# A change to a kernel

A Trainium2 kernel in raw Bass. Each change is traced through the code before it is run; then its result is given, and at the end why.

## The inputs

The reference program's inputs, by name, type and shape:

~~~text
x: float32 [4, 256, 128]
ctx_768: float32 [4, 256, 96]
mask_BxS2_bk0: bool [4, 256]
g_xattn: float32 [1]
g_ffn: float32 [1]
L0_xattn_ln_x_g: float32 [96]
L0_xattn_ln_x_b: float32 [96]
L0_xattn_ln_l_g: float32 [128]
L0_xattn_ln_l_b: float32 [128]
L0_xattn_qn_g: float32 [64]
L0_xattn_kn_g: float32 [64]
L0_xattn_Wq: float32 [128, 128]
L0_xattn_Wkv: float32 [256, 96]
L0_xattn_Wlkv: float32 [256, 128]
L0_xattn_Wo: float32 [128, 128]
L0_xattn_bo: float32 [128]
L0_ffn_expert_sel: float32 [32, 128]
L0_ffn_keys: float32 [32, 128, 64]
L0_ffn_values: float32 [32, 64, 128]
~~~

## The kernel

This version passes the check below. Parts that the changes do not touch are left out, as marked.

~~~python
from contextlib import ExitStack
import numpy as np
import concourse.bass as bass
from concourse import mybir
P = 128
ALU = mybir.AluOpType
ACT = mybir.ActivationFunctionType
F32 = mybir.dt.float32
F32R = mybir.dt.float32r
BF16 = mybir.dt.bfloat16
U8 = mybir.dt.uint8
B, S, D, DC = 4, 256, 128, 96
HEADS, DH = 2, 64
E, F = 32, 64
TOP = 4
SH = 97
EC = E * F // P
NT = B * S // P
BT = S // P
KT = 2 * BT
HALF = 2
HB = B // HALF
HT = NT // HALF
HN = HT * P
G = 6
GR = G - HEADS
NR = KT * HEADS + BT * HEADS
LN_EPS = 1e-5
RMS_EPS = 1e-8
BIG = 2.0 ** 100
# ... lines 31 to 36 stand in the diff
V_LG, V_LB, V_CG, V_CB, V_QG, V_KG, V_GX, V_GF = range(8)
A_COLS = A_VEC + 8
B_WO, B_SEL = 0, HEADS * WOA
# ... lines 40 to 79 stand in the diff
        def sb(name, shape, dt=F32):
            return ctx.enter_context(nc.sbuf_tensor(name, shape, dt))
        def sem(name):
            return ctx.enter_context(nc.semaphore(name))
        x = sb("x", [P, NT, D])
        cx = sb("cx", [P, NT, DC])
        wa = sb("wa", [P, A_COLS])
        wb = sb("wb", [P, B_COLS])
        mask_u8 = sb("mask_u8", [P, B, S], U8)
        keys = sb("keys", [P, EC * P])
        values = sb("values", [P, EC * P])
        ident = sb("ident", [P, P])
        ident_b = sb("ident_b", [P, P], BF16)
        expand = sb("expand", [3 * E, EC * P], BF16)
        shift_l = sb("shift_l", [SH, B, KT * P], BF16)
        shift_r = sb("shift_r", [SH, B, S], BF16)
        mask_b = sb("mask_b", [P, B, KT * P], BF16)
        k_hi, k_lo = sb("k_hi", [P, EC * P], F32R), sb("k_lo", [P, EC * P], F32R)
        v_hi, v_lo = sb("v_hi", [P, EC * P], F32R), sb("v_lo", [P, EC * P], F32R)
        sel_hi, sel_lo = sb("sel_hi", [P, E], F32R), sb("sel_lo", [P, E], F32R)
        tanh_g = sb("tanh_g", [P, 2])
        bn_in = sb("bn_in", [P, HALF, 2 * HT, 6])
        mv_in = sb("mv_in", [P, HALF, 2 * HT, 2])
        var_in = sb("var_in", [P, HALF, 2 * HT])
# ... lines 104 to 110 stand in the diff
        sq = sb("sq", [P, B, NR, DH])
        ss = sb("ss", [P, B, NR])
        ms = sb("ms", [P, B, NR])
        ln_qk = sb("ln_qk", [P, HALF, HB * NR])
        rs_qk = sb("rs_qk", [P, HALF, 4, HB * NR])
        qk = sq
        kT_hi, kT_lo = sb("kT_hi", [P, B, KT * P], F32R), sb("kT_lo", [P, B, KT * P], F32R)
        qT_hi, qT_lo = sb("qT_hi", [P, B, S], F32R), sb("qT_lo", [P, B, S], F32R)
        gq = sb("gq", [P, 1])
        junk = sb("junk", [P, 2, KT * P], BF16)
        mx = sb("mx", [P, B, BT, HEADS])
        shift_c = sb("shift_c", [P, B, BT, SH], BF16)
        prob = sb("prob", [P, 2, KT, S])
        oT = sb("oT", [DH + 1, 2, HEADS, S])
        rsum = sb("rsum", [P, NT, HEADS])
        rsum_g = sb("rsum_g", [P, NT, HEADS])
        x_mid0 = sb("x_mid0", [P, NT, D])
        x_mid = sb("x_mid", [P, NT, D])
# ... lines 129 to 133 left out
        xm = xn
        xm_hi, xm_lo = sb("xm_hi", [P, HALF, HN], F32R), sb("xm_lo", [P, HALF, HN], F32R)
        logit = sb("logit", [P, NT, E + 8])
# ... lines 137 to 152 stand in the diff
        H_BANK, G_BANK, ACC_BANK = (0, 1), 2, (3, 7)
        in_x = [sem(f"in_x{h}") for h in range(HALF)]
        in_cx = [sem(f"in_cx{h}") for h in range(HALF)]
        in_wa, in_wb, in_mask = sem("in_wa"), sem("in_wb"), sem("in_mask")
        in_keys, in_values = sem("in_keys"), sem("in_values")
        out_done = sem("out_done")
# ... lines 159 to 167 stand in the diff
        ms_ready, qk_ready = sem("ms_ready"), sem("qk_ready")
        qk_lo_ready = sem("qk_lo_ready")
        max_taken, mx_ready, shift_set = sem("max_taken"), sem("mx_ready"), sem("shift_set")
        mid_ready, var_mid_ready, xm_ready, xm_lo_ready = sem("mid_ready"), sem("var_mid_ready"), sem("xm_ready"), sem("xm_lo_ready")
# ... lines 172 to 177 stand in the diff
        prob_ready, oT_ready = sem("prob_ready"), sem("oT_ready")
        xm_hi_ready, exp_ready, gateT_ready = sem("xm_hi_ready"), sem("exp_ready"), sem("gateT_ready")
        relu_ready, yT_ready = sem("relu_ready"), sem("yT_ready")
        inT_done, proj_done, qkT_done = sem("inT_done"), sem("proj_done"), sem("qkT_done")
        max_done, mxT_done, score_done = sem("max_done"), sem("mxT_done"), sem("score_done")
        attend_done, out_done_pe, xmT_done = sem("attend_done"), sem("out_done_pe"), sem("xmT_done")
        logit_done, gateT_done = sem("logit_done"), sem("gateT_done")
        up_done, spread_done, down_done, resT_done = sem("up_done"), sem("spread_done"), sem("down_done"), sem("resT_done")
        def vec(v):
            return wa[:, A_VEC + v:A_VEC + v + 1]
        block = ctx.enter_context(nc.Block())
        @block.sync
        def _(sp):
            for h in range(HALF):
                t = slice(HT * h, HT * h + HT)
                sp.dma_start(x[:, t, :], x_in[:, t, :]).then_inc(in_x[h], 16)
                sp.dma_start(cx[:, t, :], ctx_in[:, t, :]).then_inc(in_cx[h], 16)
                if h == 0:
                    sp.dma_start(wa[:, :], wa_in).then_inc(in_wa, 16)
                    sp.dma_start(mask_u8[:, :, :].rearrange("p b s -> p (b s)"),
                                 mask_in.to_broadcast([P, B * S])).then_inc(in_mask, 16)
            sp.dma_start(wb[:, :], wb_in).then_inc(in_wb, 16)
            sp.dma_start(keys[:, :], keys_in).then_inc(in_keys, 16)
            sp.dma_start(values[:, :], values_in).then_inc(in_values, 16)
            for h in range(HALF):
                t = slice(HT * h, HT * h + HT)
# ... lines 204 to 207 left out
        def _(pool):
            pool.memset(ident[:, :], 0.0).then_inc(ident_zero, 1)
            pool.wait_ge(ident_zero, 1)
            pool.affine_select(out=ident[:, :], in_=ident[:, :], compare_op=ALU.not_equal, fill=1.0, base=0,
# ... lines 212 to 218 stand in the diff
            pool.memset(shift_c[:, :, :, 32:SH:64], 1.0).then_inc(shift_ready, 1)
            pool.memset(ident_b[:, :], 0.0).then_inc(ident_zero, 1)
            pool.wait_ge(ident_zero, 2)
            pool.affine_select(out=ident_b[:, :], in_=ident_b[:, :], compare_op=ALU.not_equal, fill=1.0, base=0,
# ... lines 223 to 261 stand in the diff
            def then(ins):
                steps[0] += 1
                ins.then_inc(dve_step, 1)
                dve.wait_ge(dve_step, steps[0])
            def newton(y, v, w):
# ... lines 267 to 273 stand in the diff
                dve.wait_ge(in_cx[h], 16)
                for j in range(HT):
                    last = dve.bn_stats(bn_in[:, h, HT + j, :], cx[:, HT * h + j, :])
                then(last)
                for j in range(2 * HT):
                    last = dve.bn_aggr(mv_in[:, h, j, :], bn_in[:, h, j, :])
                then(last)
# ... lines 281 to 286 stand in the diff
                for j in range(HT):
                    last = dve.tensor_scalar(xn[:, HT * h + j, :], x[:, HT * h + j, :], mv_in[:, h, j, 0:1],
                                             rs_in[:, h, 3, j:j + 1], ALU.subtract, ALU.mult)
                    last = dve.tensor_scalar(cn[:, HT * h + j, :], cx[:, HT * h + j, :], mv_in[:, h, HT + j, 0:1],
                                             rs_in[:, h, 3, HT + j:HT + j + 1], ALU.subtract, ALU.mult)
                    last.then_inc(xn_ready, 1)
                if h == 0:
# ... lines 294 to 310 stand in the diff
                dve.tensor_scalar(ms[:, bb, :], ss[:, bb, :], 1.0 / DH, RMS_EPS * RMS_EPS, ALU.mult, ALU.max).then_inc(ms_ready, 1)
                dve.wait_ge(ms_ready, h + 1)
                dve.wait_ge(y0_qk, h + 1)
                newton(rs_qk[:, h, 0, :], ms[:, bb, :].rearrange("p b r -> p (b r)"), rs_qk[:, h, :, :])
                for b in range(HB * h, HB * h + HB):
                    r0 = NR * (b - HB * h)
                    for lo, hi, src, n in ((0, KT * HEADS, proj[:, b, :, 2:4, 0:DH], KT),
                                           (KT * HEADS, NR, proj[:, b, BT:, 0:2, 0:DH], BT)):
                        r = rs_qk[:, h, 3, r0 + lo:r0 + hi].rearrange("p (t a) -> p t a", t=n).unsqueeze(3)
                        dve.tensor_tensor(qk[:, b, lo:hi, :].rearrange("p (t a) d -> p t a d", t=n), src,
                                          r.to_broadcast([P, n, HEADS, DH]), ALU.mult).then_inc(qk_ready, 1)
            def turn_qk(h):
                for b in range(HB * h, HB * h + HB):
                    dve.wait_ge(qk_hi_ready, 2 * b + 1)
                    dve.scalar_tensor_tensor(kT_lo[:, b, :], bank[4 * h + 2 * (b % HB)][:, :], vec(V_KG),
                                             kT_hi[:, b, :].bitcast(F32), ALU.mult, ALU.subtract).then_inc(qk_lo_ready, 1)
# ... lines 327 to 342 stand in the diff
                dve.tensor_scalar(shift_c[:, bb, :, 0:SH:DH], mx[:, bb, :, :], -1.0, None, ALU.mult).then_inc(mx_ready, 1)
            def turn_max(h):
                for b in range(HB * h, HB * h + HB):
                    dve.wait_ge(mxT_done, b + 1)
                    dve.tensor_copy(shift_r[:, b, :], bank[4 * h + b % HB][0:SH, :].bitcast(BF16)[:, 0:S]).then_inc(shift_set, 1)
            def out_proj(b):
# ... lines 349 to 364 stand in the diff
                    last = dve.bn_stats(bn_mid[:, h, j, :], x_mid[:, HT * h + j, :])
                then(last)
                for j in range(HT):
                    last = dve.bn_aggr(mv_mid[:, h, j, :], bn_mid[:, h, j, :])
                then(last)
                dve.tensor_scalar(var_mid[:, h, :], mv_mid[:, h, :, 1], LN_EPS, None, ALU.add).then_inc(var_mid_ready, 1)
# ... lines 371 to 373 left out
                for j in range(HT):
                    dve.tensor_scalar(xm[:, HT * h + j, :], x_mid[:, HT * h + j, :], mv_mid[:, h, j, 0:1],
                                      rs_mid[:, h, 3, j:j + 1], ALU.subtract, ALU.mult).then_inc(xm_ready, 1)
                if h == 0:
                    dve.wait_ge(in_wb, 16)
                    dve.tensor_copy(sel_hi[:, :], wb[:, B_SEL:B_SEL + E]).then_inc(sel_ready, 1)
                    dve.wait_ge(sel_ready, 1)
                    dve.tensor_tensor(sel_lo[:, :], wb[:, B_SEL:B_SEL + E], sel_hi[:, :].bitcast(F32),
                                      ALU.subtract).then_inc(sel_ready, 1)
            def turn_mid(h):
                dve.wait_ge(xm_hi_ready, h + 1)
                dve.tensor_tensor(xm_lo[:, h, :], bank[4 * h + 2][:, :], xm_hi[:, h, :].bitcast(F32),
                                  ALU.subtract).then_inc(xm_lo_ready, 1)
            def select(h):
                t = slice(HT * h, HT * h + HT)
# ... lines 389 to 392 left out
                dve.tensor_scalar(logit[:, t, 0:E], bank[4 * h + 3][:, 0:HT * E].rearrange("p (t e) -> p t e", t=HT),
                                  SATURATED, None, ALU.min).then_inc(logit_ready, 1)
                dve.wait_ge(logit_ready, h + 1)
                for j in tiles:
                    last = dve.max(top[:, j, :], logit[:, j, 0:E])
                then(last)
                then(dve.tensor_copy(want[:, t, 0:TOP], top[:, t, 0:TOP]))
                for j in tiles:
                    last = dve.match_replace(left[:, j, :], want[:, j, :], logit[:, j, :], SENTINEL)
                dve.wait_ge(exp_ready, h + 1)
                then(dve.tensor_scalar(one_e[:, t, :], exp_l[:, t, :], 1.0, None, ALU.add))
# ... lines 404 to 424 stand in the diff
                dve.wait_ge(resT_done, h + 1)
# ... lines 426 to 432 stand in the diff
                if stage in run:
                    run[stage](at)
        @block.scalar
        def _(act):
            steps = [0]
            def start_rsqrt(y0, ln, v, ready):
                steps[0] += 1
# ... lines 440 to 446 stand in the diff
                    act.preload_act_table_set("natural_log_exp_and_others")
                act.wait_ge(var_ready, h + 1)
                start_rsqrt(rs_in[:, h, 0, :], ln_in[:, h, :], var_in[:, h, :], y0_in)
            def turn_in(h):
                for b in range(HB * h, HB * h + HB):
                    bk = bank[4 * h + b % HB]
# ... lines 453 to 470 stand in the diff
                start_rsqrt(rs_qk[:, h, 0, :], ln_qk[:, h, :], ms[:, bb, :].rearrange("p b r -> p (b r)"), y0_qk)
            def turn_qk(h):
                if h == 0:
                    act.wait_ge(gq_ready, 1)
                for b in range(HB * h, HB * h + HB):
                    act.wait_ge(qkT_done, 2 * b + 1)
                    act.activation(kT_hi[:, b, :], bank[4 * h + 2 * (b % HB)][:, :], ACT.Copy, scale=vec(V_KG)).then_inc(qk_hi_ready, 1)
                    act.wait_ge(qkT_done, 2 * b + 2)
                    act.activation(qT_hi[:, b, :], bank[4 * h + 2 * (b % HB) + 1][:, 0:S], ACT.Copy, scale=gq[:, :]).then_inc(qk_hi_ready, 1)
            def weights(b, a):
                h, n = b // HB, HEADS * b + a
                for i in range(2):
# ... lines 483 to 485 left out
                    act.activation(prob[:, n % 2, 2 * i:2 * i + 2, :], bank[4 * h + 2 + i][:, :].rearrange("p (t s) -> p t s", t=2),
                                   ACT.Exp).then_inc(prob_ready, 1)
            def attend(b, a):
                h, n = b // HB, HEADS * b + a
                act.wait_ge(attend_done, n + 1)
                if b >= 2:
                    act.wait_ge(out_done_pe, BT * (b - 1))
                act.activation(oT[:, b % 2, a, :], bank[4 * h + a][0:DH + 1, 0:S], ACT.Copy).then_inc(oT_ready, 1)
            def norm_mid(h):
                act.wait_ge(var_mid_ready, h + 1)
                start_rsqrt(rs_mid[:, h, 0, :], ln_mid[:, h, :], var_mid[:, h, :], y0_mid)
            def turn_mid(h):
                act.wait_ge(xmT_done, h + 1)
# ... lines 499 to 504 stand in the diff
                act.wait_ge(gateT_done, h + 1)
                act.activation(gateT[:, h, :], bank[4 * h][0:3 * E, :].bitcast(BF16)[:, 0:HN], ACT.Copy).then_inc(gateT_ready, 1)
            def up(h, c):
                n = EC * h + c
                act.wait_ge(up_done, n + 1)
# ... lines 510 to 519 stand in the diff
            for stage, at in SCHEDULE:
                if stage in run:
                    run[stage](at)
        @block.tensor
        def _(pe):
# ... lines 525 to 529 left out
            def turn_in(h):
                if h == 0:
                    pe.wait_ge(ident_ready, 1)
                for b in range(HB * h, HB * h + HB):
                    bk = bank[4 * h + b % HB]
                    pe.wait_ge(xn_ready, BT * (b + 1))
                    for t in range(BT):
                        pe.transpose(bk[:, P * t:P * t + P], xn[:, BT * b + t, :], ident[:, :])
# ... lines 538 to 564 stand in the diff
                    pe.wait_ge(qk_ready, 2 * (b + 1))
                    for kind, tiles, first in ((0, KT, 0), (1, BT, KT)):
                        bk = bank[4 * h + 2 * (b % HB) + kind]
                        for t in range(tiles):
# ... lines 569 to 585 stand in the diff
                pe.wait_ge(mx_ready, h + 1)
                for b in range(HB * h, HB * h + HB):
                    bk = bank[4 * h + b % HB][0:SH, :].bitcast(BF16)
                    for t in range(BT):
                        last = pe.transpose(bk[:, P * t:P * t + P], shift_c[:, b, t, :], ident_b[:, :])
                    last.then_inc(mxT_done, 1)
# ... lines 592 to 598 stand in the diff
                for i in range(2):
                    bk = bank[4 * h + 2 + i]
                    if (b % HB, a) != (0, 0):
                        pe.wait_ge(prob_ready, 2 * (n - 1) + i + 1)
                    for t in range(2 * i, 2 * i + 2):
                        o = bk[:, S * (t % 2):S * (t % 2) + S]
                        keys_t = slice(P * t, P * t + P)
                        pe.matmul(o, shift_l[DH * a:DH * a + 33, b, keys_t], shift_r[DH * a:DH * a + 33, b, :], start=True, stop=False)
                        last = product(o, (kT_hi[rows, b, keys_t], kT_lo[rows, b, keys_t]),
                                       (qT_hi[rows, b, :], qT_lo[rows, b, :]), False, True)
                    last.then_inc(score_done, 1)
            def attend(b, a):
                h, n = b // HB, HEADS * b + a
                if n == 0:
                    pe.wait_ge(ones_ready, B)
                if b % HB:
                    pe.wait_ge(mid_ready, BT * b)
                pe.wait_ge(prob_ready, 2 * n + 2)
                for t in range(KT):
                    last = pe.matmul(bank[4 * h + a][0:DH + 1, 0:S], proj[:, b, t, 4 + a, :], prob[:, n % 2, t, :],
                                     start=(t == 0), stop=(t == KT - 1))
                last.then_inc(attend_done, 1)
            def out_proj(b):
# ... lines 622 to 624 left out
                pe.wait_ge(oT_ready, HEADS * (b + 1))
# ... lines 626 to 630 left out
            def turn_mid(h):
                pe.wait_ge(prob_ready, 2 * HEADS * HB * (h + 1))
                for j in range(HT * h, HT * h + HT):
                    pe.wait_ge(xm_ready, j + 1)
                    t = j - HT * h
                    last = pe.transpose(bank[4 * h + 2][:, P * t:P * t + P], xm[:, j, :], ident[:, :])
                last.then_inc(xmT_done, 1)
            def select(h):
# ... lines 639 to 642 left out
                for t in range(HT):
                    tt = slice(P * t, P * t + P)
                    last = product(bank[4 * h + 3][:, E * t:E * t + E], (xm_hi[:, h, tt], xm_lo[:, h, tt]),
                                   (sel_hi[:, :], sel_lo[:, :]), True, True)
                last.then_inc(logit_done, 1)
            def turn_gates(h):
                pe.wait_ge(gates_ready, h + 1)
                bk = bank[4 * h][0:3 * E, :].bitcast(BF16)
                for t in range(HT):
                    src = gate_p[:, HT * h + t, :, :].rearrange("p i e -> p (i e)")
                    last = pe.transpose(bk[:, P * t:P * t + P], src, ident_b[:, :])
                last.then_inc(gateT_done, 1)
            def up(h, c):
# ... lines 656 to 662 stand in the diff
                if n >= 2:
                    pe.wait_ge(relu_ready, n - 1)
                product(bank[H_BANK[n % 2]][:, :], (k_hi[:, cc], k_lo[:, cc]), (xm_hi[:, h, :], xm_lo[:, h, :]),
                        True, True).then_inc(up_done, 1)
                if n >= 1:
                    pe.wait_ge(hid_ready, n)
                pe.matmul(bank[G_BANK][:, :], expand[:, cc], gateT[:, h, :], start=True, stop=True).then_inc(spread_done, 1)
            def down(h, c):
# ... lines 671 to 681 stand in the diff
                for t in range(HT):
                    last = pe.transpose(bank[ACC_BANK[h]][:, P * t:P * t + P], yT[:, h, P * t:P * t + P], ident[:, :])
                last.then_inc(resT_done, 1)
            run = {"turn_in": turn_in, "project": project, "turn_qk": turn_qk, "row_max": row_max, "turn_max": turn_max,
                   "weights": lambda at: weights(*at), "attend": lambda at: attend(*at), "out_proj": out_proj,
                   "turn_mid": turn_mid, "select": select, "turn_gates": turn_gates,
                   "up": lambda at: up(*at), "down": lambda at: down(*at), "finish": finish}
            for stage, at in SCHEDULE:
                if stage in run:
                    run[stage](at)
def kernel(**inputs):
# ... lines 693 to 696 left out
    def tiles(t):
        return np.ascontiguousarray(t.reshape(NT, P, t.shape[-1]).transpose(1, 0, 2))
    wa = np.zeros((P, A_COLS), f32)
    wa[:, 0:P] = a["L0_xattn_Wq"].T
    wa[:, P:A_CTX] = a["L0_xattn_Wlkv"].T
    wa[0:DC, A_CTX:A_VEC] = a["L0_xattn_Wkv"].T
    wa[:, A_VEC + V_LG] = a["L0_xattn_ln_l_g"]
# ... lines 704 to 732 left out
~~~

## The check

Each version is built for the chip and then run in the instruction-level simulator with its race detector on. The run must end, and the outputs must be finite and agree with the reference within bounds. A version can fail by a data race, a semaphore race, a deadlock, NaN or inf, wrong values, a read of memory that it has not written, or a refusal by the build. The simulator fills memory that was never written with NaN and refuses most reads of bytes that still belong to an earlier tile.

## Change 1, to the kernel above

~~~diff
--- before.py
+++ after.py
@@ -31,6 +31,7 @@
 SATURATED = 16.6355323
 SENTINEL = -3.0e38
 TAKEN = -1.0e38
+LAG, FIRST_UP, PACE, PACE1, DOWN_LAG = 4.05, 17.5, 0.8, 1, 2
 WOA = D + 1
 A_LAT, A_CTX = 0, G * DH
 A_VEC = A_CTX + 4 * DH
@@ -40,40 +41,39 @@
 B_COLS = B_SEL + E
 def schedule():
     def attention(h):
-        yield ("norm_in", h)
-        yield ("turn_in", h)
-        yield ("project", h)
-        yield ("norm_qk", h)
-        yield ("turn_qk", h)
-        yield ("row_max", h)
-        yield ("turn_max", h)
-        pairs = [(b, a) for b in range(HB * h, HB * h + HB) for a in range(HEADS)]
-        for n, (b, a) in enumerate(pairs):
-            yield ("weights", (b, a))
-            if n:
-                yield ("attend", pairs[n - 1])
-            if n >= HEADS and n % HEADS == 0:
-                yield ("out_proj", b - 1)
-        yield ("attend", pairs[-1])
-        yield ("out_proj", pairs[-1][0])
-        yield ("norm_mid", h)
-        yield ("turn_mid", h)
-        yield ("select", h)
-        yield ("turn_gates", h)
+        b0 = HB * h
+        units = [(b, a) for b in range(b0, b0 + HB) for a in range(HEADS)]
+        yield 0, "stats_in", h
+        yield 1, "norm_in", h
+        yield 2, "turn_in", h
+        yield 3, "project", b0
+        yield 3.5, "project", b0 + 1
+        yield 4, "norm_qk", h
+        yield 5, "turn_qk", h
+        yield 6, "row_max", b0
+        yield 6.5, "row_max", b0 + 1
+        yield 7, "turn_max", h
+        for n, unit in enumerate(units):
+            yield 8 + n, "weights", unit
+            yield 9.2 + n, "attend", unit
+        yield 10.8, "out_proj", b0
+        yield 12.8, "out_proj", b0 + 1
+        yield 14, "norm_mid", h
+        yield 15, "turn_mid", h
+        yield 16, "select", h
+        yield 17, "turn_gates", h
     def experts(h):
         for c in range(EC):
-            yield ("up", (h, c))
-            if c:
-                yield ("down", (h, c - 1))
-        yield ("down", (h, EC - 1))
-        yield ("finish", h)
-    first, second = list(attention(0)), list(attention(1))
-    fill = list(experts(0))
-    order = first
-    while second or fill:
-        order += fill[:1] + second[:1]
-        fill, second = fill[1:], second[1:]
-    return order + list(experts(1))
+            yield c, "up", (h, c)
+            yield c + 1.1, "split", (h, c)
+            yield c + DOWN_LAG + 0.2, "down", (h, c)
+        yield EC + DOWN_LAG, "finish", h
+    places = [(p, 0, s, a) for p, s, a in attention(0)]
+    places += [(p + LAG, 1, s, a) for p, s, a in attention(1)]
+    places += [(5.5, 3, "split_keys", 0), (7.5, 3, "split_values", 0)]
+    places += [(FIRST_UP + PACE * p, 2, s, a) for p, s, a in experts(0)]
+    places += [(FIRST_UP + PACE * EC + PACE1 * p, 2, s, a) for p, s, a in experts(1)]
+    return [(s, a) for _, _, s, a in sorted(places, key=lambda e: e[:2])]
 def gated_block(nc, x_in, ctx_in, wa_in, wb_in, mask_in, keys_in, values_in, out):
     SCHEDULE = schedule()
     with ExitStack() as ctx:
@@ -104,7 +104,7 @@
         ln_in = sb("ln_in", [P, HALF, 2 * HT])
         rs_in = sb("rs_in", [P, HALF, 4, 2 * HT])
         xn = sb("xn", [P, NT, D])
-        cn = sb("cn", [P, NT, DC])
+        cn = cx
         xnT = sb("xnT", [P, B, S])
         cnT = sb("cnT", [DC, B, S])
         proj = sb("proj", [P, B, KT, G, DH + 1])
@@ -137,16 +137,16 @@
         top = sb("top", [P, NT, 8])
         want = sb("want", [P, NT, 8])
         left = sb("left", [P, NT, E + 8])
-        exp_l = sb("exp_l", [P, NT, E])
-        one_e = sb("one_e", [P, NT, E])
+        exp_l = keys[:, 3 * HN:3 * HN + NT * E].rearrange("p (t e) -> p t e", t=NT)
+        one_e = keys[:, 3 * HN + NT * E:4 * HN].rearrange("p (t e) -> p t e", t=NT)
         sig = sb("sig", [P, NT, E])
         gate = sb("gate", [P, NT, E])
-        gate_r = sb("gate_r", [P, 2, NT, E])
+        gate_r = sb("gate_r", [P, NT, E])
         gate_p = sb("gate_p", [P, NT, 3, E], BF16)
         gateT = sb("gateT", [3 * E, HALF, HN], BF16)
-        relu = keys[:, 0:2 * HN].rearrange("p (i n) -> p i n", i=2)
-        hid = keys[:, 2 * HN:4 * HN].rearrange("p (i n) -> p i n", i=2)
-        hid_hi, hid_lo = sb("hid_hi", [P, 2, HN], F32R), sb("hid_lo", [P, 2, HN], F32R)
+        relu = sb("relu", [P, 2, HN])
+        hid = keys[:, 0:3 * HN].rearrange("p (i n) -> p i n", i=3)
+        hid_hi, hid_lo = sb("hid_hi", [P, 3, HN], F32R), sb("hid_lo", [P, 3, HN], F32R)
         yT = xn[:, :, :].rearrange("p (h t) d -> p h (t d)", h=HALF)
         res = x_mid0
         bank = [ctx.enter_context(nc.psum_tensor(f"bank{i}", [P, 512], F32)) for i in range(8)]
@@ -159,9 +159,7 @@
         ident_zero, ident_ready, ident_b_ready = sem("ident_zero"), sem("ident_ready"), sem("ident_b_ready")
         ones_ready, zeros_ready, shift_ready, expand_ready = sem("ones_ready"), sem("zeros_ready"), sem("shift_ready"), sem("expand_ready")
         sentinels_ready = sem("sentinels_ready")
-        split_w = sem("split_w")
-        squares_ready = sem("squares_ready")
-        hid_hi_ready = sem("hid_hi_ready")
+        split_lo = sem("split_lo")
         dve_step = sem("dve_step")
         gq_ready, mask_ready, sel_ready = sem("gq_ready"), sem("mask_ready"), sem("sel_ready")
         var_ready, xn_ready = sem("var_ready"), sem("xn_ready")
@@ -172,6 +170,7 @@
         logit_ready, gates_ready = sem("logit_ready"), sem("gates_ready")
         hid_ready, hid_lo_ready = sem("hid_ready"), sem("hid_lo_ready")
         res_ready = sem("res_ready")
+        split_hi, squares_ready, hid_hi_ready = sem("split_hi"), sem("squares_ready"), sem("hid_hi_ready")
         tanh_ready, act_step = sem("tanh_ready"), sem("act_step")
         y0_in, y0_qk, y0_mid = sem("y0_in"), sem("y0_qk"), sem("y0_mid")
         inT_ready, proj_ready, qk_hi_ready = sem("inT_ready"), sem("proj_ready"), sem("qk_hi_ready")
@@ -212,7 +211,7 @@
                                pattern=[[-1, P]], channel_multiplier=1).then_inc(ident_ready, 1)
             for b in range(B):
                 pool.memset(proj[:, b, :, G - HEADS:G, DH:DH + 1], 1.0).then_inc(ones_ready, 1)
-            pool.memset(shift_l[:, :, :], 0.0).then_inc(zeros_ready, 1)
+            pool.memset(shift_l[:, :, :], 1.0).then_inc(zeros_ready, 1)
             pool.memset(mask_b[:, :, S:], 0.0).then_inc(zeros_ready, 1)
             pool.memset(shift_c[:, :, :, :], 0.0).then_inc(zeros_ready, 1)
             pool.wait_ge(zeros_ready, 3)
@@ -223,39 +222,16 @@
                                pattern=[[-1, P]], channel_multiplier=1).then_inc(ident_b_ready, 1)
             pool.memset(logit[:, :, E:], SENTINEL).then_inc(sentinels_ready, 1)
             pool.memset(want[:, :, TOP:], SENTINEL).then_inc(sentinels_ready, 1)
-            def squares(h):
-                for b in range(HB * h, HB * h + HB):
-                    pool.wait_ge(proj_ready, 3 * (b + 1))
-                    kk = proj[:, b, :, 2:4, 0:DH]
-                    qq = proj[:, b, BT:, 0:2, 0:DH]
-                    pool.tensor_tensor(sq[:, b, 0:KT * HEADS, :].rearrange("p (t a) d -> p t a d", t=KT), kk, kk,
-                                       ALU.mult).then_inc(squares_ready, 1)
-                    pool.tensor_tensor(sq[:, b, KT * HEADS:, :].rearrange("p (t a) d -> p t a d", t=BT), qq, qq,
-                                       ALU.mult).then_inc(squares_ready, 1)
-            def hidden_hi(h, c):
-                n = EC * h + c
-                pool.wait_ge(hid_ready, n + 1)
-                if n >= 2:
-                    pool.wait_ge(down_done, n - 1)
-                pool.tensor_scalar(hid_hi[:, n % 2, :], hid[:, n % 2, :], 1.0, None, ALU.mult).then_inc(hid_hi_ready, 1)
             def background():
                 pool.memset(expand[:, :], 0.0).then_inc(expand_ready, 1)
                 for i in range(3):
                     pool.wait_ge(expand_ready, i + 1)
                     pool.affine_select(out=expand[:, :], in_=expand[:, :], compare_op=ALU.not_equal, fill=1.0,
                                        base=-E * i, pattern=[[-1, E], [0, F]], channel_multiplier=1).then_inc(expand_ready, 1)
-                for src, hi, lo, arrived in ((keys, k_hi, k_lo, in_keys), (values, v_hi, v_lo, in_values)):
-                    pool.wait_ge(arrived, 16)
-                    pool.tensor_scalar(hi[:, :], src[:, :], 1.0, None, ALU.mult).then_inc(split_w, 1)
-                    pool.wait_ge(split_w, 1 if hi is k_hi else 3)
-                    pool.tensor_tensor(lo[:, :], src[:, :], hi[:, :].bitcast(F32), ALU.subtract).then_inc(split_w, 1)
-            for stage, at in SCHEDULE:
-                if stage == "norm_qk":
-                    squares(at)
-                    if at == 0:
-                        background()
-                if stage == "up":
-                    hidden_hi(*at)
+                for n, (src, hi, lo) in enumerate(((keys, k_hi, k_lo), (values, v_hi, v_lo))):
+                    pool.wait_ge(split_hi, n + 1)
+                    pool.tensor_tensor(lo[:, :], src[:, :], hi[:, :].bitcast(F32), ALU.subtract).then_inc(split_lo, 1)
+            background()
         @block.vector
         def _(dve):
             steps = [0]
@@ -267,7 +243,7 @@
                 then(dve.scalar_tensor_tensor(w[:, 1, :], y, -0.5, y, ALU.mult, ALU.mult))
                 then(dve.tensor_tensor(w[:, 2, :], w[:, 1, :], v, ALU.mult))
                 then(dve.scalar_tensor_tensor(w[:, 3, :], w[:, 2, :], 1.5, y, ALU.add, ALU.mult))
-            def norm_in(h):
+            def stats_in(h):
                 dve.wait_ge(in_x[h], 16)
                 for j in range(HT):
                     dve.bn_stats(bn_in[:, h, j, :], x[:, HT * h + j, :])
@@ -281,6 +257,7 @@
                 dve.tensor_scalar(var_in[:, h, 0:HT], mv_in[:, h, 0:HT, 1], 1.0 + LN_EPS, LN_EPS * LN_EPS,
                                   ALU.mult, ALU.add)
                 dve.tensor_scalar(var_in[:, h, HT:], mv_in[:, h, HT:, 1], LN_EPS, None, ALU.add).then_inc(var_ready, 1)
+            def norm_in(h):
                 dve.wait_ge(var_ready, h + 1)
                 dve.wait_ge(y0_in, h + 1)
                 newton(rs_in[:, h, 0, :], var_in[:, h, :], rs_in[:, h, :, :])
@@ -294,17 +271,15 @@
                     dve.wait_ge(in_mask, 16)
                     dve.wait_ge(zeros_ready, 3)
                     dve.tensor_scalar(mask_b[:, :, 0:S], mask_u8[:, :, :], BIG, -BIG, ALU.mult, ALU.add).then_inc(mask_ready, 1)
-                    for a in range(HEADS):
-                        one, row = DH * a, DH * a + 32
-                        dve.memset(shift_l[one:one + 1, :, :], 1.0).then_inc(mask_ready, 1)
-                        dve.tensor_scalar(shift_l[row:row + 1, :, 0:S], mask_u8[row:row + 1, :, :], BIG, -BIG,
-                                          ALU.mult, ALU.add).then_inc(mask_ready, 1)
+                    dve.wait_ge(mask_ready, 1)
+                    for row in range(32, SH, DH):
+                        dve.tensor_copy(shift_l[row:row + 1, :, :], mask_b[row:row + 1, :, :]).then_inc(mask_ready, 1)
                     dve.wait_ge(in_wa, 16)
                     dve.tensor_scalar(gq[:, :], vec(V_QG), float(DH) ** -0.5, None, ALU.mult).then_inc(gq_ready, 1)
                     dve.wait_ge(gq_ready, 1)
             def norm_qk(h):
                 for b in range(HB * h, HB * h + HB):
-                    dve.wait_ge(squares_ready, 2 * (b + 1))
+                    dve.wait_ge(squares_ready, 3 * (b + 1))
                     last = dve.tensor_reduce(ss[:, b, :], sq[:, b, :, :], mybir.AxisListType.X, ALU.add)
                 then(last)
                 bb = slice(HB * h, HB * h + HB)
@@ -327,16 +302,18 @@
                     dve.wait_ge(qk_hi_ready, 2 * b + 2)
                     dve.scalar_tensor_tensor(qT_lo[:, b, :], bank[4 * h + 2 * (b % HB) + 1][:, 0:S], gq[:, :],
                                              qT_hi[:, b, :].bitcast(F32), ALU.mult, ALU.subtract).then_inc(qk_lo_ready, 1)
-            def row_max(h):
-                for b in range(HB * h, HB * h + HB):
-                    for i in range(BT * HEADS):
-                        n = BT * HEADS * b + i
-                        dve.wait_ge(max_done, n + 1)
-                        if n >= 2:
-                            dve.wait_ge(max_taken, n - 1)
-                        dve.tensor_tensor_reduce(junk[:, n % 2, :], bank[4 * h + i][:, :], mask_b[:, b, :], 1.0, SENTINEL,
-                                                 ALU.add, ALU.max, mx[:, b, i // HEADS, i % HEADS:i % HEADS + 1]).then_inc(max_taken, 1)
-                dve.wait_ge(max_taken, BT * HEADS * HB * (h + 1))
+            def row_max(b):
+                h = b // HB
+                for i in range(BT * HEADS):
+                    n = BT * HEADS * b + i
+                    dve.wait_ge(max_done, n + 1)
+                    if n >= 2:
+                        dve.wait_ge(max_taken, n - 1)
+                    dve.tensor_tensor_reduce(junk[:, n % 2, :], bank[4 * h + i][:, :], mask_b[:, b, :], 1.0, SENTINEL,
+                                             ALU.add, ALU.max, mx[:, b, i // HEADS, i % HEADS:i % HEADS + 1]).then_inc(max_taken, 1)
+                if b % HB < HB - 1:
+                    return
+                dve.wait_ge(max_taken, BT * HEADS * (b + 1))
                 bb = slice(HB * h, HB * h + HB)
                 if h == 0:
                     dve.wait_ge(shift_ready, 1)
@@ -349,16 +326,23 @@
                 h = b // HB
                 for t in range(BT):
                     j = BT * b + t
-                    bk = bank[4 * h + t]
                     dve.wait_ge(out_done_pe, j + 1)
-                    then(dve.reciprocal(rsum[:, j, :], bk[:, 0:2 * WOA].rearrange("p (a n) -> p a n", a=HEADS)[:, :, D]))
-                    if j == 0:
-                        dve.wait_ge(tanh_ready, 1)
-                    then(dve.tensor_scalar(rsum_g[:, j, :], rsum[:, j, :], tanh_g[:, 0:1], None, ALU.mult))
-                    then(dve.scalar_tensor_tensor(x_mid0[:, j, :], bk[:, 0:D], rsum_g[:, j, 0:1], x[:, j, :],
-                                                  ALU.mult, ALU.add))
-                    dve.scalar_tensor_tensor(x_mid[:, j, :], bk[:, WOA:WOA + D], rsum_g[:, j, 1:2], x_mid0[:, j, :],
-                                             ALU.mult, ALU.add).then_inc(mid_ready, 1)
+                    last = dve.reciprocal(rsum[:, j, :],
+                                          bank[4 * h + t][:, 0:2 * WOA].rearrange("p (a n) -> p a n", a=HEADS)[:, :, D])
+                then(last)
+                if b == 0:
+                    dve.wait_ge(tanh_ready, 1)
+                then(dve.tensor_scalar(rsum_g[:, BT * b:BT * b + BT, :], rsum[:, BT * b:BT * b + BT, :], tanh_g[:, 0:1],
+                                       None, ALU.mult))
+                for t in range(BT):
+                    j = BT * b + t
+                    last = dve.scalar_tensor_tensor(x_mid0[:, j, :], bank[4 * h + t][:, 0:D], rsum_g[:, j, 0:1],
+                                                    x[:, j, :], ALU.mult, ALU.add)
+                then(last)
+                for t in range(BT):
+                    j = BT * b + t
+                    dve.scalar_tensor_tensor(x_mid[:, j, :], bank[4 * h + t][:, WOA:WOA + D], rsum_g[:, j, 1:2],
+                                             x_mid0[:, j, :], ALU.mult, ALU.add).then_inc(mid_ready, 1)
             def norm_mid(h):
                 dve.wait_ge(mid_ready, HT * (h + 1))
                 for j in range(HT):
@@ -404,21 +388,24 @@
                 then(dve.reciprocal(sig[:, t, :], one_e[:, t, :]))
                 then(dve.scalar_tensor_tensor(gate[:, t, :], left[:, t, 0:E], TAKEN, sig[:, t, :], ALU.is_lt, ALU.mult))
                 then(dve.tensor_copy(gate_p[:, t, 0, :], gate[:, t, :]))
-                then(dve.tensor_tensor(gate_r[:, 0, t, :], gate[:, t, :], gate_p[:, t, 0, :], ALU.subtract))
-                then(dve.tensor_copy(gate_p[:, t, 1, :], gate_r[:, 0, t, :]))
-                dve.tensor_tensor(gate_p[:, t, 2, :], gate_r[:, 0, t, :], gate_p[:, t, 1, :], ALU.subtract).then_inc(gates_ready, 1)
+                then(dve.tensor_tensor(gate_r[:, t, :], gate[:, t, :], gate_p[:, t, 0, :], ALU.subtract))
+                then(dve.tensor_copy(gate_p[:, t, 1, :], gate_r[:, t, :]))
+                dve.tensor_tensor(gate_p[:, t, 2, :], gate_r[:, t, :], gate_p[:, t, 1, :], ALU.subtract).then_inc(gates_ready, 1)
             def up(h, c):
                 n = EC * h + c
                 dve.wait_ge(relu_ready, n + 1)
                 dve.wait_ge(spread_done, n + 1)
-                if n >= 2:
-                    dve.wait_ge(hid_hi_ready, n - 1)
-                    dve.wait_ge(hid_lo_ready, n - 1)
-                dve.tensor_tensor(hid[:, n % 2, :], bank[G_BANK][:, :], relu[:, n % 2, :], ALU.mult).then_inc(hid_ready, 1)
+                if n >= 3:
+                    dve.wait_ge(hid_hi_ready, n - 2)
+                    dve.wait_ge(hid_lo_ready, n - 2)
+                dve.tensor_tensor(hid[:, n % 3, :], bank[G_BANK][:, :], relu[:, n % 2, :], ALU.mult).then_inc(hid_ready, 1)
+            def split(h, c):
+                n = EC * h + c
+                dve.wait_ge(hid_ready, n + 1)
                 dve.wait_ge(hid_hi_ready, n + 1)
-                if n >= 2:
-                    dve.wait_ge(down_done, n - 1)
-                dve.tensor_tensor(hid_lo[:, n % 2, :], hid[:, n % 2, :], hid_hi[:, n % 2, :].bitcast(F32),
+                if n >= 3:
+                    dve.wait_ge(down_done, n - 2)
+                dve.tensor_tensor(hid_lo[:, n % 3, :], hid[:, n % 3, :], hid_hi[:, n % 3, :].bitcast(F32),
                                   ALU.subtract).then_inc(hid_lo_ready, 1)
             def finish(h):
                 t = slice(HT * h, HT * h + HT)
@@ -426,7 +413,8 @@
                 dve.scalar_tensor_tensor(res[:, t, :].rearrange("p t d -> p (t d)"), bank[ACC_BANK[h]][:, :],
                                          tanh_g[:, 1:2], x_mid[:, t, :].rearrange("p t d -> p (t d)"),
                                          ALU.mult, ALU.add).then_inc(res_ready, 1)
-            run = {"norm_in": norm_in, "norm_qk": norm_qk, "turn_qk": turn_qk, "row_max": row_max, "turn_max": turn_max,
+            run = {"stats_in": stats_in, "norm_in": norm_in, "norm_qk": norm_qk, "turn_qk": turn_qk,
+                   "row_max": row_max, "turn_max": turn_max, "split": lambda at: split(*at),
                    "out_proj": out_proj, "norm_mid": norm_mid, "turn_mid": turn_mid, "select": select,
                    "up": lambda at: up(*at), "finish": finish}
             for stage, at in SCHEDULE:
@@ -440,7 +428,7 @@
                 act.activation(ln, v, ACT.Ln).then_inc(act_step, 1)
                 act.wait_ge(act_step, steps[0])
                 act.activation(y0, ln, ACT.Exp, scale=-0.5).then_inc(ready, 1)
-            def norm_in(h):
+            def stats_in(h):
                 if h == 0:
                     act.wait_ge(in_wa, 16)
                     act.activation(tanh_g[:, :], wa[:, A_VEC + V_GX:A_VEC + V_GF + 1], ACT.Tanh).then_inc(tanh_ready, 1)
@@ -453,18 +441,27 @@
                     act.wait_ge(inT_done, b + 1)
                     act.activation(xnT[:, b, :], bk[:, 0:S], ACT.Identity, bias=vec(V_LB), scale=vec(V_LG)).then_inc(inT_ready, 1)
                     act.activation(cnT[:, b, :], bk[0:DC, S:2 * S], ACT.Identity, bias=vec(V_CB)[0:DC], scale=vec(V_CG)[0:DC]).then_inc(inT_ready, 1)
-            def project(h):
-                for b in range(HB * h, HB * h + HB):
-                    for i in range(3):
-                        n = 3 * b + i
-                        bk = bank[4 * h + (n - 3 * HB * h + 2) % 4]
-                        act.wait_ge(proj_done, n + 1)
-                        if i < BT:
-                            src = bk[:, 0:G * DH].rearrange("p (g d) -> p g d", g=G)
-                            act.activation(proj[:, b, BT + i, :, 0:DH], src, ACT.Copy).then_inc(proj_ready, 1)
-                        else:
-                            src = bk[:, :].rearrange("p (t g d) -> p t g d", t=BT, g=4)
-                            act.activation(proj[:, b, 0:BT, 2:G, 0:DH], src, ACT.Copy).then_inc(proj_ready, 1)
+            def project(b):
+                h = b // HB
+                for i in range(3):
+                    n = 3 * b + i
+                    bk = bank[4 * h + (n - 3 * HB * h + 2) % 4]
+                    act.wait_ge(proj_done, n + 1)
+                    if i < BT:
+                        src = bk[:, 0:G * DH].rearrange("p (g d) -> p g d", g=G)
+                        dst = proj[:, b, BT + i, :, 0:DH]
+                        act.activation(sq[:, b, HEADS * (BT + i):HEADS * (BT + i + 1), :], src[:, 2:4, :], ACT.Square)
+                        act.activation(sq[:, b, HEADS * (KT + i):HEADS * (KT + i + 1), :], src[:, 0:2, :],
+                                       ACT.Square).then_inc(squares_ready, 1)
+                    else:
+                        src = bk[:, :].rearrange("p (t g d) -> p t g d", t=BT, g=4)
+                        dst = proj[:, b, 0:BT, 2:G, 0:DH]
+                        act.activation(sq[:, b, 0:HEADS * BT, :].rearrange("p (t a) d -> p t a d", t=BT), src[:, :, 0:2, :],
+                                       ACT.Square).then_inc(squares_ready, 1)
+                    act.activation(dst, src, ACT.Copy).then_inc(proj_ready, 1)
+            def split_weights(n, src, hi, arrived):
+                act.wait_ge(arrived, 16)
+                act.activation(hi[:, :], src[:, :], ACT.Copy).then_inc(split_hi, 1)
             def norm_qk(h):
                 act.wait_ge(ms_ready, h + 1)
                 bb = slice(HB * h, HB * h + HB)
@@ -499,6 +496,8 @@
                 act.activation(xm_hi[:, h, :], bank[4 * h + 2][:, :], ACT.Copy).then_inc(xm_hi_ready, 1)
             def select(h):
                 t = slice(HT * h, HT * h + HT)
+                if h == 0:
+                    act.wait_ge(split_lo, 1)
                 act.wait_ge(logit_ready, h + 1)
                 act.activation(exp_l[:, t, :], logit[:, t, 0:E], ACT.Exp, scale=-1.0).then_inc(exp_ready, 1)
             def turn_gates(h):
@@ -510,10 +509,18 @@
                 if n >= 2:
                     act.wait_ge(hid_ready, n - 1)
                 act.activation(relu[:, n % 2, :], bank[H_BANK[n % 2]][:, :], ACT.Relu).then_inc(relu_ready, 1)
+            def split(h, c):
+                n = EC * h + c
+                act.wait_ge(hid_ready, n + 1)
+                if n >= 3:
+                    act.wait_ge(down_done, n - 2)
+                act.activation(hid_hi[:, n % 3, :], hid[:, n % 3, :], ACT.Copy).then_inc(hid_hi_ready, 1)
             def finish(h):
                 act.wait_ge(down_done, EC * (h + 1))
                 act.activation(yT[:, h, :], bank[ACC_BANK[h]][:, :], ACT.Copy).then_inc(yT_ready, 1)
-            run = {"norm_in": norm_in, "turn_in": turn_in, "project": project, "norm_qk": norm_qk, "turn_qk": turn_qk,
+            run = {"stats_in": stats_in, "turn_in": turn_in, "project": project, "norm_qk": norm_qk, "turn_qk": turn_qk,
+                   "split_keys": lambda at: split_weights(0, keys, k_hi, in_keys),
+                   "split_values": lambda at: split_weights(1, values, v_hi, in_values), "split": lambda at: split(*at),
                    "weights": lambda at: weights(*at), "attend": lambda at: attend(*at), "norm_mid": norm_mid,
                    "turn_mid": turn_mid, "select": select, "turn_gates": turn_gates,
                    "up": lambda at: up(*at), "finish": finish}
@@ -538,27 +545,29 @@
                     for t in range(BT):
                         last = pe.transpose(bk[0:DC, S + P * t:S + P * t + P], cn[:, BT * b + t, :], ident[:, :])
                     last.then_inc(inT_done, 1)
-            def project(h):
-                if h == 0:
+            def project(b):
+                h = b // HB
+                if b == 0:
                     pe.wait_ge(in_wa, 16)
-                for b in range(HB * h, HB * h + HB):
-                    for i in range(3):
-                        n = 3 * b + i
-                        k = n - 3 * HB * h
-                        bk = bank[4 * h + (k + 2) % 4]
-                        pe.wait_ge(inT_ready, 2 * (b + 1))
-                        if k == 3:
-                            pe.wait_ge(inT_ready, 2 * (HB * h + 2))
-                        if k >= 4:
-                            pe.wait_ge(proj_ready, n - 3)
-                        if i < BT:
-                            last = pe.matmul(bk[:, 0:G * DH], xnT[:, b, P * i:P * i + P], wa[:, A_LAT:A_LAT + G * DH],
-                                             start=True, stop=True)
-                        else:
-                            for t in range(BT):
-                                last = pe.matmul(bk[:, 4 * DH * t:4 * DH * (t + 1)], cnT[:, b, P * t:P * t + P],
-                                                 wa[0:DC, A_CTX:A_CTX + 4 * DH], start=True, stop=True)
-                        last.then_inc(proj_done, 1)
+                for i in range(3):
+                    n = 3 * b + i
+                    k = n - 3 * HB * h
+                    bk = bank[4 * h + (k + 2) % 4]
+                    pe.wait_ge(inT_ready, 2 * (b + 1))
+                    if k == 2:
+                        pe.wait_ge(inT_ready, 2 * (HB * h + 1))
+                    if k == 3:
+                        pe.wait_ge(inT_ready, 2 * (HB * h + 2))
+                    if k >= 4:
+                        pe.wait_ge(proj_ready, n - 3)
+                    if i < BT:
+                        last = pe.matmul(bk[:, 0:G * DH], xnT[:, b, P * i:P * i + P], wa[:, A_LAT:A_LAT + G * DH],
+                                         start=True, stop=True)
+                    else:
+                        for t in range(BT):
+                            last = pe.matmul(bk[:, 4 * DH * t:4 * DH * (t + 1)], cnT[:, b, P * t:P * t + P],
+                                             wa[0:DC, A_CTX:A_CTX + 4 * DH], start=True, stop=True)
+                    last.then_inc(proj_done, 1)
             def turn_qk(h):
                 pe.wait_ge(proj_ready, 3 * HB * (h + 1))
                 for b in range(HB * h, HB * h + HB):
@@ -569,17 +578,18 @@
                             src = qk[:, b, HEADS * (first + t):HEADS * (first + t + 1), :].rearrange("p a d -> p (a d)")
                             last = pe.transpose(bk[:, P * t:P * t + P], src, ident[:, :])
                         last.then_inc(qkT_done, 1)
-            def row_max(h):
-                pe.wait_ge(qk_lo_ready, 2 * HB * (h + 1))
-                pe.wait_ge(qk_hi_ready, 2 * HB * (h + 1))
-                for b in range(HB * h, HB * h + HB):
-                    for i in range(BT * HEADS):
-                        n, t, a = BT * HEADS * b + i, i // HEADS, i % HEADS
-                        if b % HB:
-                            pe.wait_ge(max_taken, n - BT * HEADS + 1)
-                        rows = slice(DH * a, DH * a + DH)
-                        pe.matmul(bank[4 * h + i][:, :], qT_hi[rows, b, P * t:P * t + P], kT_hi[rows, b, :],
-                                  start=True, stop=True).then_inc(max_done, 1)
+            def row_max(b):
+                h = b // HB
+                if b % HB == 0:
+                    pe.wait_ge(qk_lo_ready, 2 * HB * (h + 1))
+                    pe.wait_ge(qk_hi_ready, 2 * HB * (h + 1))
+                for i in range(BT * HEADS):
+                    n, t, a = BT * HEADS * b + i, i // HEADS, i % HEADS
+                    if b % HB:
+                        pe.wait_ge(max_taken, n - BT * HEADS + 1)
+                    rows = slice(DH * a, DH * a + DH)
+                    pe.matmul(bank[4 * h + i][:, :], qT_hi[rows, b, P * t:P * t + P], kT_hi[rows, b, :],
+                              start=True, stop=True).then_inc(max_done, 1)
             def turn_max(h):
                 if h == 0:
                     pe.wait_ge(ident_b_ready, 1)
@@ -592,7 +602,7 @@
             def weights(b, a):
                 h, n = b // HB, HEADS * b + a
                 if n == 0:
-                    pe.wait_ge(mask_ready, 1 + 2 * HEADS)
+                    pe.wait_ge(mask_ready, 1 + HEADS)
                 if (b % HB, a) == (0, 0):
                     pe.wait_ge(shift_set, HB * (h + 1))
                 rows = slice(DH * a, DH * a + DH)
@@ -656,7 +666,7 @@
                 n = EC * h + c
                 cc = slice(P * c, P * c + P)
                 if n == 0:
-                    pe.wait_ge(split_w, 2)
+                    pe.wait_ge(split_lo, 1)
                     pe.wait_ge(expand_ready, 4)
                 if c == 0:
                     pe.wait_ge(gateT_ready, h + 1)
@@ -671,11 +681,11 @@
                 n = EC * h + c
                 cc = slice(P * c, P * c + P)
                 if n == 0:
-                    pe.wait_ge(split_w, 4)
+                    pe.wait_ge(split_lo, 2)
                 pe.wait_ge(hid_hi_ready, n + 1)
                 pe.wait_ge(hid_lo_ready, n + 1)
                 last = product(bank[ACC_BANK[h]][:, :], (v_hi[:, cc], v_lo[:, cc]),
-                               (hid_hi[:, n % 2, :], hid_lo[:, n % 2, :]), c == 0, c == EC - 1)
+                               (hid_hi[:, n % 3, :], hid_lo[:, n % 3, :]), c == 0, c == EC - 1)
                 last.then_inc(down_done, 1)
             def finish(h):
                 pe.wait_ge(yT_ready, h + 1)
~~~

### Trace

1. The hunks, in order.
 - Constants `LAG, FIRST_UP, PACE, PACE1, DOWN_LAG` and a `schedule()` that sorts stages by place.
 - `cn = cx`.
 - `exp_l`, `one_e` move into `keys`; `gate_r` shrinks; `relu` gets its own memory; `hid`, `hid_hi`, `hid_lo` get 3 slots.
 - Semaphores: `split_w` becomes `split_hi` and `split_lo`; `squares_ready`, `hid_hi_ready` go to ScalarE.
 - Pool: `shift_l` filled with 1.0; squares, hi splits and `hidden_hi` removed.
 - DVE: `stats_in`/`norm_in`, mask rows, `squares_ready` count, `row_max` per b, batched `out_proj`, `up`/`split`.
 - ACT: `stats_in`, squares in `project`, `split_weights`, `split_lo` wait, `split`.
 - PE: `project(b)`, `row_max(b)`, wait counts, `n % 3`.

2. Schedule. Half 0: stats 0, norm_in 1, turn_in 2, project 3 and 3.5, norm_qk 4, turn_qk 5, row_max 6 and 6.5, turn_max 7, weights 8..11, attend 9.2..12.2, out_proj 10.8 and 12.8, then 14..17. Half 1 adds 4.05: weights n=4..7 at 12.05..15.05, attend at 13.25..16.25, out_proj 14.85 and 16.85, turn_gates 21.05. DVE, ACT and PE each walk one list, so a cycle among them needs a wait on a later stage. Counted stages keep their order over the halves: project 0,1,2,3; attend n=3 (12.2) before n=4 (13.25); out_proj(1) 12.8 before out_proj(2) 14.85.

3. Does weights n=4 at 12.05, before attend n=3, break `prob`? Slot 0 was last read by attend n=2 at 11.2; n=5 at 13.05 takes slot 1, read at 12.2. ACT's wait there is in omitted lines 483-485; the order permits the slot rule. ACT attend at b=2 waits `out_done_pe` 2 (10.8) and at b=3 waits 4 (12.8). PE attend(3,0) at 15.25 waits `mid_ready` 6, met by out_proj(2) at 14.85. No backward dependence appears.

4. Space. HN=512, EC·P=2048. Bytes per partition: x 4096, cx 3072, wa 2592, wb 1160, mask_u8 1024, keys and values 16384, idents 768, expand 4096, shift_l 4096, shift_r 2048, mask_b 4096: 43432. Four weight splits 32768, sel 256, tanh and input statistics 584, ln_in and rs_in 320: 77360. xn, xnT, cnT 12288, proj 24960, sq 12288, ss/ms/ln_qk/rs_qk 1344: 128240. kT 16384, qT 8192, gq 4, junk 2048, mx 64, shift_c 1552: 156484. prob 8192, oT 4096, rsums 128, x_mid pair 8192, xm_hi/lo 8192: 185284. logit 1280, top/want 512, left 1280, sig/gate 2048, gate_r 1024, gate_p 1536, gateT 2048: 195012. relu 4096, hid_hi/lo 12288: 211396. The omitted mid statistics would take roughly 450. The Trainium skill's SBUF page leaves about 208 KiB, 212992, so this fits by about 1.1 KB, although that limit is approximate.

5. `cn = cx`. DVE `bn_stats` reads `cx`, followed by `then(last)`; `norm_in` then rewrites each tile over exactly its own input. PE reads after `xn_ready`, whose increment sits on the `cn` instruction. Input and output coincide exactly, so no shifted overlap arises.

6. Who still reads `keys` when it is reused? hid covers 0..1535, exp_l 1536..1791, one_e 1792..2047, all disjoint. Readers are ACT's `hi` copy and Pool's `lo` subtraction, which waits `split_hi`. ACT writes exp_l after `act.wait_ge(split_lo, 1)`; one_e follows `exp_ready`. The first hid write waits `spread_done` 1, and PE waited `split_lo` 1 before it. Select(1) touches other tiles of exp_l. Closed. Pool increments `split_lo` for keys, then for values; PE's first down waits 2.

7. `shift_l`. Contraction rows are 0..32 and 64..96. Rows 1..31 of `shift_l` are now 1.0; does that add anything? `shift_r` rows 1..31 are transposes of `shift_c` columns left at 0.0, as only 0, 32, 64 and 96 are set, so the addition is 1·0. Rows 32 and 96 come from `mask_b`, whose tail is Pool's zeros (`zeros_ready` 3) and head is fenced by `dve.wait_ge(mask_ready, 1)`. `range(32, 97, 64)` gives two copies, total 3, equal to `1 + HEADS`. Both operands start in the same quadrant.

8. Squares. i=0,1 write k rows `HEADS*(BT+i)` and q rows `HEADS*(KT+i)`: 4..7 and 8..11. i=2 writes rows 0..3. All 12 NR rows are covered, with groups 2:4 of latent and 0:2 of context being k. Three increments per b match `3 * (b + 1)`. The increment-less Square precedes one on the same strict FIFO.

9. DVE then reads `proj` in `norm_qk`, yet `squares_ready` fires before the last `proj` copy. Is that read unordered? Before it, `dve.wait_ge(y0_qk, h + 1)` stands; ACT increments that in `norm_qk(h)`, behind both project calls on its FIFO. The PSUM page calls that queue strict FIFO, with updates firing on completion. Closed. PE reuses project banks on `proj_ready`, which follows the squares as well.

10. Project banks: k=0..5 use 2,3,0,1,2,3. k=2 takes bank 0 after `inT_ready` for b=0, k=3 takes bank 1 after b=1, k=4 and 5 wait `proj_ready` n-3. For b=1, `row_max` waits `max_taken` n-3, giving 1..4 for n=4..7; the final DVE wait is 4(b+1)=8.

11. DVE `out_proj`: both reciprocals, `then`, scale over two tiles, `then`, both x_mid0, `then`, both x_mid with `mid_ready`. PE attend(1,0) rewrites bank 0 only at `mid_ready` 2, after both tiles. ACT tanh is waited at b=0.

12. Expert ring. DVE runs up0, up1, split0, up2, split1. Up n=3 rewrites hid slot 0 after `hid_hi_ready` 1 and `hid_lo_ready` 1. Split n=3 waits `down_done` 1; PE down0 lies at 2.2, split3 at 4.1. relu slot n%2 waits `hid_ready` n-1; bank 2 waits `hid_ready` n; H banks wait `relu_ready` n-1.

13. Boundary between halves. up15 is at 29.5, split14 29.58, down13 29.66, up16 30.3, split15 30.38, down14 30.46, down15 31.26, up17 31.3, split16 31.4, finish(0) 31.9, down16 32.5. up16 needs 14 splits (0..13); split16 needs `down_done` 14, met by down13. finish(0) needs 16 downs, the last at 31.26. Its bank is 3, while down16 starts bank 7, whose selection use ended near 20. At the end, down31 is at 47.5 and finish(1) at 48.3. No cycle.

14. Banks across halves. Experts(0) use 0..3 after turn_gates(0) at 17, while attention(1) uses 4..7. Up waits `gateT_ready`, behind the readers of banks 0, 2 and 3. The ACT hi copies into F32R follow the form `xm_hi` uses, and lo subtracts the stored hi, so the split arithmetic is kept.

15. Weighing. No deadlock, unordered access or arithmetic change was found. The riskiest new access is DVE's read of `proj` after an earlier-firing `squares_ready`; `dve.wait_ge(y0_qk, h + 1)` closes it. The remaining risk is the tight SBUF total and the omitted waits. The forecast is a pass.

Verdict before the run: it passes the check (chance of passing: 88 in 100).

### Result

The version passed the check.

## Why change 1 passed

A near version deadlocked:

~~~text
DeadlockException: Deadlock detected!
simulate(): machine quiescent with 8 timeline(s) still parked — deadlock:
  Core 0: PE waits for DVE, DVE waits for PE.
  Core 0: PE is stuck at I-1330 (EventSemaphore, just before kernel.py:628): mid_ready (Sem131) is 0 and must be >= 2. DVE I-315 (TensorScalarPtr, kernel.py:344) would add 1, but comes 6 instructions after I-305, where DVE is stuck; 7 more instructions would add to it.
  Core 0: DVE is stuck at I-305 (Reciprocal, kernel.py:330): out_done_pe (Sem165) is 0 and must be >= 1. PE I-1338 (Matmult, kernel.py:638) would add 1, but comes 7 instructions after I-1330, where PE is stuck; 7 more instructions would add to it.
[cut]
~~~

From that version to this one:

~~~diff
--- before.py
+++ after.py
@@ -57,6 +57,6 @@
             yield 8 + n, "weights", unit
             yield 9.2 + n, "attend", unit
-        yield 11.5, "out_proj", b0
-        yield 13.5, "out_proj", b0 + 1
+        yield 10.8, "out_proj", b0
+        yield 12.8, "out_proj", b0 + 1
         yield 14, "norm_mid", h
         yield 15, "turn_mid", h
~~~

The place most easily broken is the spot of `out_proj` among the attends in the new sorted schedule. DVE, ACT and PE each walk one list in order. PE's `attend(b, a)` with `b % HB` nonzero first executes `pe.wait_ge(mid_ready, BT * b)`. `mid_ready` comes from DVE's `out_proj(b - 1)`, which itself waits for `out_done_pe` from PE's `out_proj(b - 1)`. So that stage must precede attend(b, 0) in the list.

Here `yield 10.8, "out_proj", b0` lies after attend n=1 at 10.2 and before attend n=2, unit (1, 0), at 11.2. In half 1, with `LAG` 4.05, the places are 14.85 and 15.25.

The near version used 11.5. PE therefore reached attend(1, 0) first and stuck on `mid_ready` 0, needing 2, which is `BT * b` at b=1. DVE stood at the reciprocal with `out_done_pe` 0, needing 1. The Matmult that would add it came 7 instructions after PE's stuck wait. That is exactly the PE and DVE cycle of the message, and the moved yields are the only difference.

The old kernel yielded `out_proj(0)` straight after attend n=1, so the wait was safe there. The rule comes from the code, and the message confirms it.

On a chip. No chip run of this version is shown, and a pass in the simulator leaves that open.

The trace in hindsight. The forecast was right. Step 2 decided it: a cycle "needs a wait on a later stage", with out_proj at 10.8 and attends from 9.2. Step 3 compared the critical pair for half 1, 14.85 against 15.25, and step 11 named `mid_ready` 2 for attend(1,0). The half 0 pair, 10.8 against 11.2, was never set side by side, and step 15 named the `proj` read as riskiest instead of this order. The recounted places, semaphore counts and the byte sum of 211396 hold. 

Step 3 left the `prob` slot wait to omitted lines, and step 4 estimated the omitted statistics at 450 bytes. The result settles that the build found room and that the simulator found no deadlock or race.

To carry over. When stages are reordered by numeric places that all in-order engines share, compare for each cross-engine wait the place of the stage that supplies it with the place of the stage that waits, in each half.
